# Transformer block with grouped-query attention and routed plus shared experts

A Trainium2 kernel in Tile, and a series of changes to it. Each change is traced through the code, then its result is given.

The main loop runs 128 steps of `k`, 16 for each of eight sequences, and each step scores, weighs and mixes attention for one unit while later stages of earlier sequences are fitted in through `side`. Output projection reads `wo` tiles in `whole` for sequences outside `CROSSED`; inside it, `straight` and `across` multiply by weight sets that `make_sets` derives once, stores in `ws_d` and `wc_d`, and `load_set` brings back. The expert stage gathers token rows, runs gate, up and down products, and adds the results into the DRAM buffer `y_d`, whose rows from `ET_ROWS` on the generator `zeros` clears beforehand. Generators such as `make_sets`, `zeros`, `route` and `experts` advance by `next` calls at fixed steps, so the order in code follows from counting those calls. Tile supplies the semaphores and slots, and `manual_schedule` names PE, DVE, Activation, Pool and SP.

## The inputs

The reference program's inputs, by name, type and shape:

~~~text
L0_attn_x: float32 [8, 512, 256]
L0_attn_wq: float32 [256, 2048]
L0_attn_bq: float32 [2048]
L0_attn_wkv: float32 [256, 1024]
L0_attn_bkv: float32 [1024]
L0_attn_wo: float32 [2048, 256]
L0_ffn_gate_w: float32 [64, 256]
L0_ffn_w_gate: float32 [64, 256, 176]
L0_ffn_w_up: float32 [64, 256, 176]
L0_ffn_w_down: float32 [64, 176, 256]
L0_ffn_sh_gate: float32 [352, 256]
L0_ffn_sh_up: float32 [352, 256]
L0_ffn_sh_down: float32 [256, 352]
~~~

## The kernel

This version passes the check below. Parts that the changes do not touch are left out, as marked.

~~~python
import itertools
import math
from contextlib import ExitStack
import concourse.bass as bass
import concourse.tile as tile
from concourse import mybir
from concourse._compat import with_exitstack
from concourse.bass import ds, ts
from concourse.masks import make_identity
F32 = mybir.dt.float32
U32 = mybir.dt.uint32
I32 = mybir.dt.int32
BF16 = mybir.dt.bfloat16
AF = mybir.ActivationFunctionType
ALU = mybir.AluOpType
AX = mybir.AxisListType
P = 128
B, T, E = 8, 512, 256
NT = B * T
NI = T // P
BS = 32
HALF = P // 2
NB = 5
NC = E // P
G, QPG, D = 4, 4, 128
NH = G * QPG
NX, F, TOPK, CAP = 64, 176, 6, 64
FC = F // 2
NM = NX // 2
FSH = 2 * F
SH_CHUNKS = [(0, 128), (128, 128), (256, 96)]
EPS = 1e-5
NEG = -3.0e38
BIG = 3.0e38
ROW = E + NX
WARM = 14
EARLY = 5
ET_ROWS = EARLY * T
LROW = ROW + NX
TH = T // 2
JOINED_FROM, JOINED_TO = 2, (EARLY + 1) * G
CROSSED = range(1, B - 1)
@with_exitstack
def sandwich_kernel(ctx, tc, x, wq, bq_t, wkv, bk_t, bv, wo, gate_wt, w_gate, w_up, w_down,
                    sh_gate_t, sh_up_t, sh_down_t, pe_t, out):
    nc = tc.nc
    PSUM = bass.MemoryType.PSUM
    const = ctx.enter_context(tc.tile_pool(name="const", bufs=1))
    dram = ctx.enter_context(tc.tile_pool(name="dram", bufs=1, space=bass.MemoryType.DRAM))
    small = ctx.enter_context(tc.tile_pool(name="small", bufs=4))
    ps_s = ctx.enter_context(tc.tile_pool(name="ps_s", bufs=3, space=PSUM))
    ps_m = ctx.enter_context(tc.tile_pool(name="ps_m", bufs=3, space=PSUM))
    ps_o = ctx.enter_context(tc.tile_pool(name="ps_o", bufs=1, space=PSUM))
    ex_d = [dram.tile([P, QPG, NB * HALF], F32, tag=f"ex{n}_d", name=f"ex{n}_d") for n in range(2)]
    exr_d = [dram.tile([P, NI, NC * NI * BS], F32, tag=f"exr{n}_d", name=f"exr{n}_d") for n in range(2)]
    x1_d = dram.tile([NT, E], F32, tag="x1_d", name="x1_d")
    xg_d = dram.tile([ET_ROWS + 1, ROW], F32, tag="xg_d", name="xg_d")
    y_d = dram.tile([2 * (ET_ROWS + CAP), E], F32, tag="y_d", name="y_d")
    lxg_d = dram.tile([NT - ET_ROWS, LROW], F32, tag="lxg_d", name="lxg_d")
    ly_d = dram.tile([NT - ET_ROWS, E], F32, tag="ly_d", name="ly_d")
    ws_d = [dram.tile([P, 3, 2, P], F32, tag=f"ws{g}_d", name=f"ws{g}_d") for g in range(G)]
    wc_d = [dram.tile([P, 4, 2, P], F32, tag=f"wc{g}_d", name=f"wc{g}_d") for g in range(G)]
    def bank(shape, name):
        return ps_m.tile(shape, F32, tag="m", name=name)
    ident = const.tile([P, P], F32, tag="ident", name="ident")
    make_identity(nc, ident)
    mhalf = const.tile([P, NI], F32, tag="mhalf", name="mhalf")
    nc.gpsimd.memset(mhalf, -0.5)
    mhalf_abs = const.tile([P, NI], F32, tag="mhalf_abs", name="mhalf_abs")
    nc.gpsimd.memset(mhalf_abs, 0.5)
    def norm_scales(tiles, name, order=range(NI)):
        n = len(tiles)
        st = small.tile([P, n, 6], F32, tag="st", name=f"st_{name}")
# ... lines 74 to 76 left out
    def scales_of(st, n, name):
        mv = small.tile([P, n, 2], F32, tag="mv", name=f"mv_{name}")
        for i in range(n):
            nc.vector.bn_aggr(mv[:, i, :], st[:, i, :])
        ve = small.tile([P, n], F32, tag="ve", name=f"ve_{name}")
        nc.vector.tensor_scalar_add(ve, mv[:, :, 1], EPS)
        rs = small.tile([P, n], F32, tag="rs", name=f"rs_{name}")
        nc.gpsimd.tensor_tensor(rs, ve, mhalf[:, :n], ALU.pow)
        return mv, rs
    def shifts(mv, rs, name):
        shift = small.tile([P, NI], F32, tag="shift", name=f"shift_{name}")
        nc.vector.scalar_tensor_tensor(shift, mv[:, :, 0], -1.0, rs, ALU.mult, ALU.mult)
        return shift
    def scale_on_act(dst, src, rs, shift, i):
        nc.scalar.activation(dst, src, AF.Identity, bias=shift[:, i : i + 1], scale=rs[:, i : i + 1])
    def tiles_of(t):
        return [t[:, i, :] for i in range(NI)]
    def rows_of(d, first):
        return d[first : first + T, :].rearrange("(i p) e -> p i e", p=P)
    def normalize(dst, src, mv, rs, i):
        nc.vector.tensor_scalar(dst, src, mv[:, i, 0:1], rs[:, i : i + 1], ALU.subtract, ALU.mult)
    def on_act(dst, src):
        nc.scalar.copy(dst, src)
    def on_dve(dst, src):
        nc.vector.tensor_copy(dst, src)
    def transpose_rows(dst, rows, name):
        for c in range(NC):
            pt = ps_s.tile([P, T], F32, tag="s", name=f"pt_{name}_{c}")
# ... lines 105 to 117 left out
    def in_order(xt, c):
        return xt[:, c, :] if len(xt.shape) == 3 else xt[:, :, c, :, :].rearrange("p a i t -> p i a t")
    def as_taken(out, xt):
        return out if len(xt.shape) == 3 else out.rearrange("p (i a t) -> p i a t", i=NI, a=NI)
    with ExitStack() as part:
        def pool(name, bufs):
            return part.enter_context(tc.tile_pool(name=name, bufs=bufs))
# ... lines 125 to 128 left out
        ET = mybir.EngineType
        order = ExitStack()
        order.enter_context(tc.manual_schedule(engines={ET.PE, ET.DVE, ET.Activation, ET.Pool, ET.SP}))
        def load(ap, shape, name):
            t = wpool.tile(shape, F32, tag=name, name=name)
            nc.sync.dma_start(out=t, in_=ap)
            return t
        def load_x(b):
            t = p2.tile([P, NI, E], F32, tag="x", name=f"x_{b}")
# ... lines 138 to 145 left out
        warm = ps_s.tile([P, T], F32, tag="s", name="warm")
        for n in range(WARM):
            nc.tensor.matmul(warm[:, :P], lhsT=ident, rhs=ident, start=True, stop=True)
        wkv_sb = wpool.tile([P, NC, G, 2, D], F32, tag="wkv_sb", name="wkv_sb")
        for c in range(NC):
            (nc.sync, nc.scalar)[c].dma_start(out=wkv_sb[:, c], in_=wkv[ts(c, P), :].rearrange("p (g k d) -> p g k d", g=G, k=2))
        wq_first = wpool.tile([P, NC, QPG * D], F32, tag="wq_sb0", name="wq_sb0")
        nc.scalar.dma_start(out=wq_first, in_=wq[:, : QPG * D].rearrange("(c p) n -> p c n", p=P))
        bk_sb = load(bk_t, [D, G], "bk_sb")
        bq_sb = load(bq_t, [D, NH], "bq_sb")
        pe_sb = load(pe_t, [D, T], "pe_sb")
        bv_sb = load(bv.rearrange("(g d) -> d g", d=D), [D, G], "bv_sb")
        wq_sb = [wq_first] + [load(wq[:, ts(g, QPG * D)].rearrange("(c p) n -> p c n", p=P), [P, NC, QPG * D],
                                   f"wq_sb{g}") for g in range(1, G)]
        whole = {}
        def load_whole(n):
            t = whole[n] = wpool.tile([D, QPG, E], F32, tag="wc", name=f"wo_{n}")
            nc.sync.dma_start(out=t, in_=wo.rearrange("(h d) e -> d h e", d=D)[:, ts(n % G, QPG), :])
        load_whole(0)
        partial = wpool.tile([P, 2, 7, P], F32, tag="partial", name="partial")
        sg_sb, su_sb = [wpool.tile([P, NC, FSH + NX // 2], F32, tag=name, name=name) for name in ("sg_sb", "su_sb")]
        for half, (t, w) in enumerate(((sg_sb, sh_gate_t), (su_sb, sh_up_t))):
            nc.sync.dma_start(out=t[:, :, :FSH], in_=w.rearrange("(c p) n -> p c n", p=P))
            nc.sync.dma_start(out=t[:, :, FSH:],
                              in_=gate_wt.rearrange("(c p) n -> p c n", p=P)[:, :, ts(half, NX // 2)])
        sd_sb = wpool.tile([P, len(SH_CHUNKS), E], F32, tag="sd_sb", name="sd_sb")
        for n, (f0, fw) in enumerate(SH_CHUNKS):
            nc.sync.dma_start(out=sd_sb[:fw, n, :], in_=sh_down_t[ds(f0, fw), :])
        mask = wpool.tile([P, T], F32, tag="mask", name="mask")
        nc.gpsimd.memset(mask, 0.0)
        for h in range(QPG):
            square = mask[ts(h, BS), T - BS :]
            nc.gpsimd.affine_select(out=square, in_=square, pattern=[[-1, BS]], compare_op=ALU.is_ge,
                                    fill=NEG, base=0, channel_multiplier=1)
        weighed = [wpool.tile([P, NB + 1, NI, 2, BS], F32, tag=f"e{at}", name=f"e{at}") for at in range(2)]
        identb = wpool.tile([P, P], BF16, tag="identb", name="identb")
        nc.vector.tensor_copy(identb, ident)
        sorting = p3.tile([P, 2 * (CAP + T // 2) + T // 2], F32, tag="wgu_late", name="sorting", bufs=1)
        keyrow = sorting[:, 2 * (CAP + T // 2) :]
        offs = wpool.tile([P, 1], F32, tag="offs", name="offs")
        own = wpool.tile([P, 1], F32, tag="own", name="own")
        ones = wpool.tile([P, P], BF16, tag="ones", name="ones")
        upto = wpool.tile([P, P], BF16, tag="upto", name="upto")
        places = wpool.tile([P, CAP], F32, tag="places", name="places")
        turn = wpool.tile([1, NM], F32, tag="turn", name="turn")
# ... lines 191 to 208 left out
        def zeros():
            zero = p1.tile([P, ROW], F32, tag="hid", name="zero")
            nc.gpsimd.memset(zero, 0.0)
            nc.sync.dma_start(out=xg_d[ET_ROWS : ET_ROWS + 1, :], in_=zero[0:1, :])
            nc.sync.dma_start(out=y_d[ET_ROWS : ET_ROWS + CAP, :], in_=zero[:CAP, :E])
            yield
            for r in range(ET_ROWS + CAP, 2 * (ET_ROWS + CAP), P):
                n = min(P, 2 * (ET_ROWS + CAP) - r)
                nc.sync.dma_start(out=y_d[r : r + n, :], in_=zero[:n, :E])
                yield
        NK = B * NH
        seqs = {}
        live = {}
        po = {}
        def prepare(b):
            s = seqs[b] = {"kt": {}, "v": {}}
            def rows():
                s["x"] = load_x(b) if b else x_first
            def scales():
                s["scales"] = norm_scales(tiles_of(s["x"]), f"a{b}")
            def normal():
                mv, rs = s.pop("scales")
                s["xn"] = p1.tile([P, NI, E], F32, tag="xn", name=f"xn_{b}")
                for i in range(NI):
                    normalize(s["xn"][:, i, :], s["x"][:, i, :], mv, rs, i)
            def turn():
                if 0 < b <= EARLY + 1:
                    blocks = p1.tile([P, NI, NC, NI, BS], F32, tag="y", name=f"xb_a{b}")
                    def rows():
                        s["rows"] = p1.tile([P, NI, NC, NI, BS], F32, tag="y", name=f"xr_a{b}")
                        return s["rows"]
                    exchange_rows(rows, s["xn"], blocks, exr_d[0])
                    return
                s["xnt"] = p2.tile([P, NC, T], F32, tag="xnt", name=f"xnt_{b}")
                transpose_rows(s["xnt"], s["xn"], f"a{b}")
            def sort():
                s["xnt"] = p2.tile([P, NC, T], F32, tag="xnt", name=f"xnt_{b}")
                for c in range(NC):
                    nc.gpsimd.tensor_copy(as_taken(s["xnt"][:, c, :], s["rows"]), in_order(s["rows"], c))
            yield rows
            yield scales
            yield normal
            yield turn
            if 0 < b <= EARLY + 1:
                yield sort
        def keys(b, g):
# ... lines 255 to 258 left out
            kt = s["kt"][g] = p2.tile([D, T], F32, tag="kt", name=f"kt_{b}_{g}")
            nc.vector.scalar_tensor_tensor(kt, pk, bk_sb[:, g : g + 1], pe_sb, ALU.add, ALU.add)
        def values(b, g, n):
            s = seqs[b]
            if n == 0:
                s["v"][g] = p2.tile([P, NI, D], F32, tag="v", name=f"v_{b}_{g}")
            pv = bank([P, 2, D], f"pv_{b}_{g}_{n}")
            for i in range(2):
                for c in range(NC):
                    nc.tensor.matmul(pv[:, i, :], lhsT=s["xnt"][:, c, ts(2 * n + i, P)], rhs=wkv_sb[:, c, g, 1, :],
                                     start=c == 0, stop=c == NC - 1, skip_group_check=True)
            on_act(s["v"][g][:, ts(n, 2), :], pv)
# ... lines 271 to 280 left out
        def units_of(k):
            b, n = divmod(k, NH)
            g, m = divmod(n, NI)
            return b, g, m, ((NI * 2 - 1 - m, NB + 1), (m, 2))
        def key_blocks(n):
            return n // 2 + 1
        halves = {}
        def queries(k):
            half, pair = divmod(k, 2)
            b, n = divmod(half, 2 * G)
            g, inner = divmod(n, 2)
            cols = slice(1, 3) if inner else slice(0, NI, 3)
            if not pair:
                halves[half] = p2.tile([D, 2 * NI, QPG, BS], F32, tag="qt", name=f"qt_{half}")
            pq = bank([P, 2, 2, P], f"pq_{k}")
            for n in range(2):
                for c in range(NC):
                    nc.tensor.matmul(pq[:, n, :, :], lhsT=wq_sb[g][:, c, ts(2 * pair + n, D)],
                                     rhs=seqs[b]["xnt"][:, c, :].rearrange("p (u v) -> p u v", v=P)[:, cols, :],
                                     start=c == 0, stop=c == NC - 1, skip_group_check=True)
            for n in range(2):
                h = 2 * pair + n
                nc.vector.scalar_tensor_tensor(
                    halves[half][:, :, h, :].rearrange("d (u r) t -> d u r t", u=2),
                    pq[:, n, :, :].rearrange("d u (r t) -> d u r t", t=BS), bq_sb[:, g * QPG + h : g * QPG + h + 1],
                    pe_sb.rearrange("d (u r t) -> d u r t", u=NI, t=BS)[:, cols, :, :], ALU.add, ALU.add)
        joined = {}
        def join_heads(g):
            t = p3.tile([P, 4, 2, D], F32, tag="wgu" if g >= 2 else "wd", name=f"heads_{g}")
            w = wq_sb[g].rearrange("p c (n k d) -> p c k n d", k=2, d=D)
            nc.gpsimd.tensor_add(t[:, 0], w[:, 0, 1], w[:, 1, 1])
            nc.gpsimd.tensor_sub(t[:, 1], t[:, 0], w[:, 0, 0])
            nc.gpsimd.tensor_sub(t[:, 2], w[:, 0, 0], w[:, 0, 1])
            nc.gpsimd.tensor_sub(t[:, 3], w[:, 1, 0], t[:, 1])
            joined[g] = t
        def sides_of(t, c):
            tiles = t[:, c, :].rearrange("p (u v) -> p u v", v=P)
            return tiles[:, 1:3, :], tiles[:, 0:NI:3, :]
        def join_rows(b):
            (x11, x12), (x21, x22) = [sides_of(seqs[b]["xnt"], c) for c in range(NC)]
            if "rows" not in joined:
                joined["rows"] = p3.tile([P, 4, 2, P], F32, tag="wd_late", name="rows_joined", bufs=1)
# ... lines 323 to 328 left out
        def in_pairs(k):
            return k % 2 == 0 and JOINED_FROM <= k // QPG + 1 < JOINED_TO
        def product(out, factor, first=False, last=False):
            nc.tensor.matmul(out, lhsT=factor[0], rhs=factor[1], start=first, stop=last, skip_group_check=True)
        def ask(k):
            group, pair = k // QPG + 1, k % QPG // 2
            b, g = divmod(group, G)
            if pair == 0:
                for half in (2 * group, 2 * group + 1):
                    halves[half] = p2.tile([D, 2 * NI, QPG, BS], F32, tag="qt" if group % 2 else "rows",
# ... lines 339 to 353 left out
            l["r"] = r = [p3.tile([D, 2, P], F32, tag=tag, name=f"{tag}_{k}") for tag in ("gxt", "ht")]
# ... lines 355 to 358 left out
        def total(l, n, u, bank_):
            def blocks(t):
                return t.rearrange("d u (r t) -> d (u r) t", t=BS)
            nc.vector.scalar_tensor_tensor(l["out"][n][u], blocks(bank_), l["bias"][n], blocks(l["r"][u]),
                                           ALU.add, ALU.add)
        def ask_sum(k):
            l = asked[k]
            nc.vector.tensor_add(l["r"][0], l["back"][:, 0], l["r"][0])
# ... lines 367 to 371 left out
        def ask_rest(k):
            l = asked[k]
            third = ps_s.tile([P, 2, P], F32, tag="s", name=f"third_{k}")
            product(third, l["f"][3], first=True, last=True)
            total(l, 0, 1, third)
        def ask_fourth(k):
            l = asked[k]
            product(l["back"][:, 1], l["f"][4], last=True)
        def answer_fourth(k):
            l = asked.pop(k)
            total(l, 1, 0, l["back"][:, 1])
        by_rows = {}
        def rows_at(k):
            flat = p2.tile([P, NB * 2 * P], F32, tag="rows", name=f"by_rows_{k}")
# ... lines 386 to 391 left out
        def rows_of_scores(k, q):
            u, r = q // 2, 1 - q % 2
            n, end = units_of(k)[3][u]
            return u, r, 2 * n + r, end
# ... lines 396 to 401 left out
        def scores(k, q):
            b, g, m, _ = units_of(k)
            if k not in live:
                live[k] = {"least": small.tile([P, NI], F32, tag="least", name=f"least_{k}"),
                           "total": small.tile([P, NI], F32, tag="total", name=f"total_{k}")}
# ... lines 407 to 409 left out
            psc = ps_s.tile([P, T], F32, tag="s", name=f"psc_{k}_{q}")
# ... lines 411 to 419 left out
        def weigh(k):
            l = live[k]
            recip = small.tile([P, NI], F32, tag="recip", name=f"recip_{k}")
            nc.vector.reciprocal(recip, l["total"])
            engine = nc.gpsimd if k < NK - 1 else nc.vector
            for q in range(NI):
                e = blocks_of(k, q)
                engine.tensor_scalar(e, e, recip[:, q : q + 1], 1.0, ALU.mult, ALU.mult)
        def placed(k):
            first = 0
            for n, end in units_of(k)[3]:
                count = key_blocks(n)
                yield n, end, first, count
                first += count
        def turned(k):
            eb = p2.tile([P, NI, NB, 2, BS], F32, tag="eb", name=f"eb_{k}")
# ... lines 436 to 445 left out
            l["et"] = p2.tile([P, QPG, NB, HALF], F32, tag="et", name=f"et_{k}")
# ... lines 447 to 449 left out
        def turned_at_once(k, evictions=(on_act, on_dve) * 2):
            l = live[k]
            et = l["et"] = p2.tile([P, QPG, NB, HALF], F32, tag="et", name=f"et_{k}")
# ... lines 453 to 455 left out
            for n in range(0, len(terms), NI):
                some = terms[n : n + NI]
                pt = ps_s.tile([P, NI, QPG, BS], F32, tag="s", name=f"pe_{k}_{n}")
                for at, e in enumerate(some):
                    nc.tensor.transpose(pt[:, at, :, :].rearrange("p h t -> p (h t)"), e, ident)
                evictions[n // NI](rows[:, n : n + len(some), :, :], pt[:, : len(some), :, :])
        def mix(k):
            b, g, m, _ = units_of(k)
            et = live.pop(k)["et"]
            pav = [bank([P, QPG, 2, HALF], f"pav_{k}")] * 2
            if k == NK - 1:
                pav[1] = bank([P, QPG, 2, HALF], f"pav_{k}_1")
            for n, _, first, count in placed(k):
                for j in range(count):
                    nc.tensor.matmul(pav[n // NI][:, :, n % 2, :], lhsT=seqs[b]["v"][g][:, j, :], rhs=et[:, :, first + j, :],
                                     start=j == 0, stop=j == count - 1, skip_group_check=True)
            if k % 2 == 0:
                tag = "ac" if b == B - 1 and k % 4 else "ao"
                results[k // 2] = p2.tile([D, 2, QPG, P], F32, tag=tag, name=f"ao_{k}", bufs=1)
            bias = bv_sb[:, g : g + 1]
            for n, _, _, _ in placed(k):
                ao = results[k // 2][:, tiles_at(k // 2).index(n // 2), :, ts(n % 2, HALF)]
                if k == NK - 1 and n < NI:
                    nc.vector.tensor_scalar_add(ao, pav[n // NI][:, :, n % 2, :], bias)
                else:
                    nc.scalar.activation(ao, pav[n // NI][:, :, n % 2, :], AF.Identity, bias=bias)
        results = {}
        def tiles_at(j):
            return (1, 2) if j % 2 else (0, 3)
        def project(j, i):
            b, n = divmod(j, 2 * G)
            if n == 0 and i == 0:
                po[b] = [ps_o.tile([P, 2, E], F32, tag=f"o{n}", name=f"po_{b}_{n}") for n in range(2)]
            ao = results[j][:, tiles_at(j).index(i)]
            for h in range(QPG):
                nc.tensor.matmul(po[b][i // 2][:, i % 2, :], lhsT=ao[:, h, :], rhs=whole[j // 2][:, h, :],
                                 start=n == 0 and h == 0, stop=n // 2 == G - 1 and h == QPG - 1, skip_group_check=True)
        crossed, outs, sets = {}, {}, {}
        def blocks_of_whole(t):
            return t.rearrange("d (n k) (u e) -> d k u n e", k=2, u=2)
        def make_sets(g):
            w = blocks_of_whole(whole[g])
            t = p1.tile([P, 4, 2, P], F32, tag="xt2", name=f"sets_{g}")
            for k in range(2):
                nc.scalar.dma_start(out=ws_d[g][:, k], in_=w[:, k, 0])
            nc.scalar.dma_start(out=wc_d[g][:, 0], in_=w[:, 1, 1])
            nc.gpsimd.tensor_sub(t[:, 0], w[:, 0, 1], w[:, 0, 0])
            nc.gpsimd.tensor_sub(t[:, 1], w[:, 1, 1], t[:, 0])
            yield
            nc.gpsimd.tensor_sub(t[:, 2], w[:, 1, 1], w[:, 0, 1])
            nc.gpsimd.tensor_sub(t[:, 3], w[:, 1, 0], t[:, 1])
            yield
            nc.scalar.dma_start(out=wc_d[g][:, 1:], in_=t[:, :3])
            nc.scalar.dma_start(out=ws_d[g][:, 2], in_=t[:, 3])
            yield
        def load_set(n, which):
            d, count = (ws_d, wc_d)[which][n % G], (3, 4)[which]
            if n % 2 and n < (EARLY + 1) * G - 1:
                homes = [((p3, "gx"), (p3, "gx"), (p3, "gx")), ((p3, "dd"), (p3, "dd"), (p3, "dd"), (p2, "gt"))][which]
                tiles = []
                for k, (q, tag) in enumerate(homes):
                    t = q.tile([P, 2, P], F32, tag=tag, name=f"set{which}_{n}_{k}", bufs=3 if q is p3 else 1)
                    nc.sync.dma_start(out=t.rearrange("p n e -> p (n e)"), in_=d[:, k].rearrange("p n e -> p (n e)"))
                    tiles.append(t)
            else:
                t = wpool.tile([P, count, 2, P], F32, tag=("ws", "wc")[which], name=f"set{which}_{n}")
                nc.sync.dma_start(out=t.rearrange("p k n e -> p (k n e)"), in_=d.rearrange("p k n e -> p (k n e)"))
                tiles = [t[:, k] for k in range(count)]
            sets[n, which] = tiles
        def sides_of_results(j):
            (x11, x12), (x21, x22) = [[results[j][:, u].rearrange("d (n k) q -> d k n q", k=2)[:, k] for k in range(2)]
                                      for u in range(2)]
            return x11, x12, x21, x22
        def cross(j):
            x11, x12, x21, x22 = sides_of_results(j)
            t = crossed[j] = p2.tile([D, 4, 2, P], F32, tag="ac", name=f"crossed_{j}", bufs=1)
            nc.gpsimd.tensor_add(t[:, 1], x21, x22)
            nc.gpsimd.tensor_sub(t[:, 2], t[:, 1], x11)
            nc.gpsimd.tensor_sub(t[:, 3], x11, x21)
            nc.gpsimd.tensor_sub(t[:, 0], x12, t[:, 2])
        def multiply(j, factors, name, tag):
            bank_ = ps_o.tile([P, len(factors[0]), P], F32, tag=tag, name=f"{name}_{j}")
            for pair in range(2):
                for n, (a, w) in enumerate(factors[pair]):
                    nc.tensor.matmul(bank_[:, n, :], lhsT=a, rhs=w, start=pair == 0 and n == 0,
                                     stop=pair == 1 and n == len(factors[0]) - 1, skip_group_check=True)
            return bank_
        def straight(j):
            x11, x12, _, x22 = sides_of_results(j)
            w = sets[j // 2, 0]
            po[j, 0] = multiply(j, [[(x[:, n], w[k][:, n]) for k, x in enumerate((x11, x12, x22))] for n in range(2)],
                                "ps", "o0")
        def across(j):
            w, t = sets[j // 2, 1], crossed.pop(j)
            po[j, 1] = multiply(j, [[(t[:, k, n], w[k][:, n]) for k in range(4)] for n in range(2)], "pc", "o1")
        def add_up(j, part):
            b, n = divmod(j, 2 * G)
            sums, bank_ = partial[:, n % 2, (0, 3)[part] : (3, 7)[part], :], po.pop((j, part))
            if n < 2:
                on_act(sums, bank_)
            else:
                nc.vector.tensor_add(sums, bank_, sums)
        def combine(b, odd):
            t = partial[:, odd]
            if not odd:
                outs[b] = p1.tile([P, NI, E], F32, tag="xn", name=f"o_{b}")
# ... lines 562 to 584 left out
        def projections_before(k):
            j, odd, b, n, last = projected(k)
            if b in CROSSED and not odd:
                cross(j)
# ... lines 589 to 597 left out
        def projections_end(k):
            j, odd, b, n, last = projected(k)
            if b in CROSSED:
                if last and not odd:
                    add_up(j, 1)
                if n == 2 * G - 2 and odd:
                    combine(b, 0)
        keyed = [None]
        def keys_at(b):
            return sorting[:, ts(b % 2, CAP + T // 2)]
# ... lines 608 to 614 left out
        def route(b, xg, l):
# ... lines 616 to 619 left out
            most = small.tile([P, NI], F32, tag="most", name=f"most_{b}")
            nc.vector.tensor_reduce(most, pg, AX.X, ALU.max, negate=True)
            sc = p1.tile([P, NI, NX], F32, tag="sc", name=f"sc_{b}")
            total = small.tile([P, NI], F32, tag="gtotal", name=f"gtotal_{b}")
# ... lines 624 to 627 left out
            recip = small.tile([P, NI], F32, tag="grecip", name=f"grecip_{b}")
            nc.vector.reciprocal(recip, total)
            top = small.tile([P, NI, 8], F32, tag="top", name=f"top_{b}")
            left = p1.tile([P, NI, NX], F32, tag="sc", name=f"left_{b}")
# ... lines 632 to 640 left out
            chosen = p1.tile([P, NI, NX], BF16, tag="chosen", name=f"chosen_{b}")
            nc.vector.tensor_scalar(chosen, left, 0.0, None, ALU.is_lt)
            if b >= EARLY:
# ... lines 644 to 651 left out
                at = table["places"] = p1.tile([P, NI, NX], F32, tag="sc", name=f"places_{b}")
                nc.vector.tensor_add(at, pp[:, :NI, :], base.unsqueeze(1).to_broadcast([P, NI, NX]))
                nc.vector.tensor_mul(at, at, chosen)
                if b + 1 < B:
                    table["base"] = p1.tile([P, NX], F32, tag="base", name=f"base_{b + 1}", bufs=2)
# ... lines 657 to 676 left out
        def tables():
            room = p2.tile([P, T], F32, tag="gt", name="tables", bufs=1)
# ... lines 679 to 698 left out
            idx = p1.tile([P, NM, 2], U32, tag="idx", name="idx")
# ... lines 700 to 702 left out
        def free_slots():
            first, both = table["first"], table["room"][:NX, : 2 * CAP]
            nc.vector.tensor_scalar(both[:, :CAP], first, 0.0, None, ALU.is_gt)
            taken = p1.tile([NX, 1], F32, tag="taken", name="taken_sum")
# ... lines 707 to 710 left out
            room = p1.tile([NX, 1], F32, tag="room", name="room")
# ... lines 712 to 716 left out
            table["base"] = p1.tile([P, NX], F32, tag="base", name=f"base_{EARLY}", bufs=2)
# ... lines 718 to 731 left out
            work = table["work"] = p1.tile([1, 1 + NM], I32, tag="work", name="work")
# ... lines 733 to 736 left out
        def start_pair(m):
            l = pairs[m] = {"m": m}
            l["gx"] = p3.tile([P, ROW], F32, tag="gx", name=f"gx_{m}", bufs=3)
# ... lines 740 to 742 left out
        def load_gate_up(key):
            l, queue = pairs[key], nc.sync if key == "late" else nc.scalar
            m = l["m"]
            l["wgu"] = p3.tile([P, 2, 2, 2, F], F32, name=f"wgu_{key}", **l.get("wgu_at", {"tag": "wgu"}))
# ... lines 747 to 749 left out
        def load_down(key):
            l, queue = pairs[key], nc.sync if key == "late" else nc.scalar
            m = l["m"]
            l["wd"] = p3.tile([FC, 2, 2, E], F32, name=f"wd_{key}", **l.get("wd_at", {"tag": "wd"}))
            queue.dma_start(out=l["wd"].rearrange("p e c h -> p e (c h)"),
                            in_=w_down[ds(m * 2, 2)].rearrange("e (p c) h -> p e (c h)", p=FC))
        def turn_rows(key):
            l = pairs[key]
            pt = ps_s.tile([P, 2, P], F32, tag="s", name=f"ptx_{key}")
# ... lines 759 to 761 left out
            l["gxt"] = p3.tile([P, 2, P], F32, tag="gxt", name=f"gxt_{key}")
            on_dve(l["gxt"], pt)
            l["gw"] = p3.tile([P, 2], F32, tag="gw", name=f"gw_{key}", bufs=4)
            nc.vector.tensor_copy(l["gw"], l["gx"][:, E + 2 * key : E + 2 * key + 2])
        def gate_up(key):
# ... lines 767 to 772 left out
            l["hid"] = p3.tile([P, F], F32, tag="xhid", name=f"hid_{key}")
# ... lines 774 to 780 left out
        def turn_hidden(key):
            l = pairs[key]
            pt = ps_s.tile([P, 2, P], F32, tag="s", name=f"pth_{key}")
# ... lines 784 to 786 left out
            l["ht"] = p3.tile([FC, 2, P], F32, tag="ht", name=f"ht_{key}")
            on_dve(l["ht"], pt[:FC])
        def down(key):
# ... lines 790 to 795 left out
            dd = l["dd"] = p3.tile([P, E], F32, tag="dd", name=f"dd_{key}", bufs=3)
# ... lines 797 to 802 left out
        def scatter(m):
            nc.gpsimd.indirect_dma_start(
                out=y_d[:, :], out_offset=bass.IndirectOffsetOnAxis(ap=table["idx"][:, m, 1:2], axis=0),
                in_=pairs.pop(m)["dd"], in_offset=None, compute_op=ALU.add)
        def marks(m, scores, places_, name, pool, tag):
            at = small.tile([P, 2, NI, 2], F32, tag="at", name=f"at_{name}")
            for n, t in enumerate((places_, scores)):
                nc.vector.tensor_copy(at[:, n, :, :], t[:, :, ds(m * 2, 2)])
            t = pool.tile([P, 2, NI, 2, CAP], F32, tag=tag, name=f"marks_{name}")
# ... lines 812 to 816 left out
        def gather(key, parts):
            pt = ps_s.tile([P, 2, P], F32, tag="s", name=f"ptx_{key}")
# ... lines 819 to 823 left out
            gxt = pairs[key]["gxt"] = p3.tile([P, 2, P], F32, tag="gxt", name=f"gxt_{key}")
            on_dve(gxt, pt)
        def turn_scores(marked, name, pool, tag, bufs=None):
            pt = ps_s.tile([P, T], F32, tag="s", name=f"pgt_{name}")
            for i in range(NI):
                nc.tensor.transpose(pt[:, ts(i, P)], marked[:, i, :], ident)
            gt = pool.tile([P, T], F32, tag=tag, name=f"gt_{name}", bufs=bufs)
            on_act(gt, pt)
            return gt
        def experts():
            yield from tables()
            yield
            later = free_slots()
            for m in range(NM + 5):
                if m < NM:
                    start_pair(m)
                for behind_, step in ((5, down), (3, gate_up), (4, turn_hidden), (1, load_gate_up), (3, load_down)):
                    if 0 <= m - behind_ < NM:
                        step(m - behind_)
                yield
                if 0 <= m - 3 < NM:
                    gate_up_hidden(m - 3)
                if 0 <= m - 5 < NM:
                    scatter(m - 5)
                if 0 <= m - 2 < NM:
                    turn_rows(m - 2)
                if m >= 2:
                    next(later, None)
                if m == NM + 4:
                    pairs["all"] = True
                yield
        def output(b, y, x1):
            mv, rs = norm_scales(tiles_of(y), f"y{b}")
            shift = small.tile([P, NI], F32, tag="shift", name=f"shift_y{b}")
# ... lines 858 to 867 left out
        def finish(b, tags):
            ys = [q.tile([P, NI, E], F32, tag=tag, name=f"y{n}_{b}") for n, (q, tag) in enumerate(tags[:2])]
# ... lines 870 to 877 left out
        def residual(b, q, tag):
            x1 = q.tile([P, NI, E], F32, tag=tag, name=f"x1_{b}")
            nc.sync.dma_start(out=x1, in_=rows_of(x1_d, b * T))
            return x1
        def shared(b, xt2, l, tags="mmmmmm"):
            hid = p1.tile([P, len(SH_CHUNKS), T], F32, tag="hid", name=f"hid_{b}")
            tags, todo = iter(tags), {}
            def part(py, n, tiles=range(NI)):
                fw = SH_CHUNKS[n][1]
                for i in tiles:
                    nc.tensor.matmul(py[i // 2][:, i % 2, :], lhsT=hid[:fw, n, ts(i, P)], rhs=sd_sb[:fw, n, :],
                                     start=n == 2 and i % 2 == 0, stop=False, skip_group_check=True)
            def late(py):
                l["y"] = p1.tile([P, NI, E], F32, tag="y", name=f"y_{b}")
# ... lines 892 to 898 left out
            for n, (f0, fw) in reversed(list(enumerate(SH_CHUNKS))):
                mw = min(P, fw + NX // 2)
                pgu = []
                for w_sb, name in ((sg_sb, "psg"), (su_sb, "psu")):
                    tag = next(tags)
                    pp = (bank([P, T], f"{name}_{b}_{n}") if tag == "m" else
                          ps_s.tile([P, T], F32, tag=tag, name=f"{name}_{b}_{n}"))
# ... lines 906 to 909 left out
                gs = (p2.tile([P, T], F32, tag="qt", name=f"gs_{b}_{n}") if b == B - 2 and n == 0 else
                      p2.tile([P, T], F32, tag="gs", name=f"gs_{b}_{n}", bufs=1))
                if b < B - 1:
                    nc.scalar.activation(gs[:fw, :], pgu[0][:fw, :], AF.Tanh, scale=0.5)
                if fw < P:
                    l["lg"] = p1.tile([NX, T], F32, tag="y", name=f"lg_{b}")
# ... lines 916 to 919 left out
                def hidden(n=n, fw=fw, gs=gs, pgu=pgu):
                    nc.vector.scalar_tensor_tensor(gs[:fw, :], gs[:fw, :], 1.0, pgu[0][:fw, :], ALU.add, ALU.mult)
                    nc.vector.scalar_tensor_tensor(hid[:fw, n, :], gs[:fw, :], 0.5, pgu[1][:fw, :], ALU.mult, ALU.mult)
# ... lines 923 to 929 left out
            def products(i, py, first, last):
                for n, (f0, fw) in enumerate(SH_CHUNKS):
                    nc.tensor.matmul(py, lhsT=hid[:fw, n, ts(i, P)], rhs=sd_sb[:fw, n, :], start=first and n == 0,
                                     stop=last and n == len(SH_CHUNKS) - 1, skip_group_check=True)
            y = l["y"] = p1.tile([P, NI, E], F32, tag="y", name=f"y_{b}")
# ... lines 935 to 946 left out
        def feed_forward(b):
            xt, sums = seqs[b]["x"], po.pop(b, None)
            l = {}
            def copies():
# ... lines 951 to 954 left out
                l["o"] = p1.tile([P, NI, E], F32, tag="xn", name=f"o_{b}")
                for n in range(2):
                    nc.scalar.copy(l["o"][:, ts(n, 2), :], sums[n])
            def scales(src, name):
                l["scales"] = norm_scales(tiles_of(src), f"{name}{b}")
# ... lines 960 to 969 left out
            def store():
                (nc.scalar if b < EARLY else nc.sync).dma_start(out=rows_of(x1_d, b * T), in_=xt)
            def rows():
                mv, rs = l.pop("scales")
                l["xg"] = p1.tile([P, NI, ROW], F32, tag="xg", name=f"xg_{b}")
# ... lines 975 to 980 left out
            def turn():
                if b < EARLY - 1:
                    l["xt2"] = p1.tile([P, NI, NC, NI, BS], F32, tag="xt2", name=f"xt2_{b}")
                    blocks = p1.tile([P, NI, NC, NI, BS], F32, tag="xn", name=f"xb_f{b}")
                    exchange_rows(lambda: l["xt2"], l["xg"], blocks, exr_d[1])
                    return
                l["xt2"] = p1.tile([P, NC, T], F32, tag="xt2", name=f"xt2_{b}")
                transpose_rows(l["xt2"], l["xg"], f"f{b}")
            def gate():
                l["r"] = route(b, l["xg"], l)
                next(l["r"])
            def shared_gate():
                l["f"] = shared(b, l["xt2"], l, "mmmmss" if b == B - 2 else "msmsms")
                next(l["f"])
            def go(which, n=1):
                return lambda: [next(l[which]) for _ in range(n)]
            steps = {
                "2D": copies, "3M": lambda: scales(l["o"], "o"), "4A": residual_sums,
                "5M": lambda: scales(xt, "f"), "5B": store, "6A": rows,
                "6M": turn, "7A": shared_gate, "7B": go("f"), "8A": gate,
                "8D": go("r"), "9D": go("r"),
            }
            def choice_behind(steps):
                choose, then = steps.pop("8D"), steps.get("9A", lambda: None)
                return steps | {"9A": lambda: (choose(), then())}
            if b == B - 2:
                steps["6D"] = steps.pop("6M")
            if b < B - 2:
                steps |= {"9A": go("f"), "9B": go("f"), "11A": go("f"), "11B": go("f")}
            if b < EARLY:
                steps |= {"10A": go("r"), "10D": go("r", 2),
                          "11D": go("r", 2), "12A": go("f"), "12D": go("r", 2), "13A": go("f"), "13D": go("r", 2)}
                steps["7M"], steps["7D"] = steps.pop("7A"), steps.pop("7B")
                if b == EARLY - 1:
                    steps["6D"] = steps.pop("6M")
                    return choice_behind(steps)
                steps = choice_behind(steps)
                return {
                    f"{int(at[:-1]) + (int(at[:-1]) > 6)}{at[-1]}": step for at, step in steps.items()}
            def mark():
                l["marks"] = marks(table["m"], l["xg"][:, :, E:ROW], table["places"], b, p1, "y")
            def gather_rows():
                gather("late", [(l["xg"], l["marks"][0])])
                l["gt"] = turn_scores(l.pop("marks")[1], b, *((p1, "xn") if b == EARLY else (p2, "gt", 1)))
            def begin_output():
                x1 = residual(b, p1, "xn") if b == EARLY else xt
                l["out"] = output(b, l["y"], x1)
                next(l["out"])
            def down_late():
                down("late")
                l["dd"] = pairs["late"]["dd"]
# ... lines 1032 to 1041 left out
        def last_part(before):
# ... lines 1043 to 1048 left out
            xt2 = p2.tile([P, NC, T], F32, tag="rows", name=f"xt2_{b}")
            st = small.tile([P, NI, 6], F32, tag="st", name=f"st_f{b}")
# ... lines 1051 to 1055 left out
            py6 = [ps_o.tile([P, 2, E], F32, tag=f"o{n}", name=f"py_{b - 1}_{n}") for n in range(2)]
# ... lines 1057 to 1060 left out
            xg = p1.tile([P, NI, ROW], F32, tag="xg", name=f"xg_{b}")
# ... lines 1062 to 1089 left out
            py = l["py"] = [ps_o.tile([P, 2, E], F32, tag=f"o{n}", name=f"py_{b}_{n}") for n in range(2)]
# ... lines 1091 to 1104 left out
        def last_output(py, x1):
            b = B - 1
            root = small.tile([P, NI], F32, tag="root", name="root_first")
            nc.scalar.sqrt(root, mhalf_abs)
            st = small.tile([P, NI, 6], F32, tag="st", name=f"st_y{b}")
            mv = small.tile([P, NI, 2], F32, tag="mv", name=f"mv_y{b}")
# ... lines 1111 to 1114 left out
            ve = small.tile([P, NI], F32, tag="ve", name=f"ve_y{b}")
            nc.vector.tensor_scalar_add(ve, mv[:, :, 1], EPS)
            root = small.tile([P, NI], F32, tag="root", name=f"root_y{b}")
            nc.scalar.sqrt(root, ve)
            down = small.tile([P, NI], F32, tag="shift", name=f"down_y{b}")
            nc.vector.tensor_scalar_mul(down, mv[:, :, 0], -1.0)
            y = p2.tile([P, NI, E], F32, tag="xnt", name=f"y_{b}")
# ... lines 1122 to 1125 left out
            rs = small.tile([P, NI], F32, tag="rs", name=f"rs_y{b}")
# ... lines 1127 to 1131 left out
        EARLY_TAGS = [(p3, "wgu"), (p3, "wd")]
        FINISHED_AT = (1, 2, 5, 6, 8)
        def finish_early():
            rows = [finish(b, EARLY_TAGS + [[(p1, "xn"), (p2, "xnt")][b % 2]]) for b in range(EARLY)]
            def at(n, mixed):
                for b, first in reversed(list(enumerate(FINISHED_AT))):
                    if first <= n <= first + 3 if mixed else n in (first, first + 2):
                        next(rows[b])
            return at
# ... lines 1141 to 1151 left out
        values(0, 0, 1)
        behind, ahead, making = {}, iter(()), iter(())
        loads = {}
        for n in range(CROSSED[0] * G, (CROSSED[-1] + 1) * G):
            if n >= (EARLY + 1) * G - 1:
                at = (NI * n + 2, NI * n + 3)
            else:
                at = [n // G * NH + first for first in ((0, 2), (4, 5), (8, 11), (12, 13))[n % G]]
            for which, first in enumerate(at):
                loads.setdefault(first, []).append((n, which))
        routed, zeroing = experts(), zeros()
        twice, finishing = False, 0
        FIRST_FREE = (EARLY + 1) * NH + 6
        def side(s, place):
            behind.pop(f"{s}{place}", lambda: None)()
        for k in range(NK):
            b, s = divmod(k, NH)
            active = k >= EARLY * NH + 14
            if k == NK - 5:
                rows_at(NK - 2)
                rows_at(NK - 1)
            scores(k, 3)
            scores(k, 2)
# ... lines 1175 to 1186 left out
            if in_pairs(k - 2):
                answer_fourth(k - 2)
            quiet = in_pairs(k) and not (b and s in ((10, 12) if b < EARLY else (12,)))
            if quiet:
                projections(k)
                ask(k)
            if k == NK - 1:
                projections(k)
                turned_at_once(k - 1, (on_dve,) * NI)
# ... lines 1196 to 1198 left out
            if b <= EARLY and s == 7:
                next(ahead)()
            side(s, "A")
            if k < NK - 1 and not quiet:
                projections(k)
            side(s, "B")
            asked_for = {2: (4, 5), 3: (6,), 4: (7,)}.get(k, (k + 2,) if JOINED_TO * QPG <= k + 2 < NK else ())
            if active and s == 3:
                for q in asked_for:
                    queries(q)
                asked_for = ()
            if active and not finishing:
                next(routed, None)
            if s == 9 and b <= EARLY + 1:
                next(ahead)()
# ... lines 1214 to 1232 left out
            if b <= EARLY and s == 8:
                next(ahead)()
            if active and not finishing:
                next(routed, None)
            for _ in range((0, 0, 1, 1, 1, 1, 0, 0, 0, 0, 0, 0, 2, 2, 2, 2, 2, 2, 2, 2, 2, 1, 1)[k] if k < NH + 7 else 0):
                next(zeroing, None)
            if k in (1, 4, 7, 10):
                join_heads({1: 2, 4: 3, 7: 0, 10: 1}[k])
            if k == 2 or s == 11 and b < EARLY:
                join_rows(b + 1 if s == 11 else 0)
            if k == FIRST_FREE:
                work = table["work"]
                table["rest"] = nc.values_load(work[0:1, 0:1], min_val=0, max_val=NM - 1)
                table["m"] = nc.values_load(work[0:1, 1:2], (ET.DVE, ET.SP), min_val=0, max_val=NM - 1)
                pairs["late"] = {"m": table["m"], "wgu_at": {"tag": "wgu_late", "bufs": 1},
                                 "wd_at": {"tag": "wd_late", "bufs": 1}}
                load_gate_up("late")
            if k == FIRST_FREE + 2:
# ... lines 1251 to 1254 left out
            if k % NI == 0 and 1 <= k // NI <= G:
                making = make_sets(k // NI - 1)
            next(making, None)
            for n, which in loads.get(k, ()):
                load_set(n, which)
            if k % NI == 2 and k // NI and k // NH not in CROSSED:
                load_whole(k // NI)
# ... lines 1262 to 1264 left out
            if s in ((6, 8, 9) if b == EARLY + 1 else (10,) if b <= EARLY else ()):
                next(ahead)()
            if k not in (2, 3):
                group_step(k)
            twice = active and k > EARLY * NH + NH
            if twice and not finishing:
                next(routed, None)
            if finishing:
                finish_at(k - finishing, False)
# ... lines 1274 to 1284 left out
        with tc.For_i(0, table["rest"], 1) as n:
# ... lines 1286 to 1290 left out
            for b in range(EARLY, B):
                q, tag = [(p1, "hid"), (wpool, "e0"), (wpool, "e1")][b - EARLY]
                xg = q.tile([P, NI, LROW], F32, tag=tag, name=f"rest_xg_{b}")
# ... lines 1294 to 1306 left out
            for b in range(EARLY, B - 1):
                y = p2.tile([P, NI, E], F32, tag="xnt", name=f"rest_y_{b}")
# ... lines 1309 to 1326 left out
def kernel(**inputs):
# ... lines 1328 to 1351 left out
    for name, v in ins.items():
        v = np.ascontiguousarray(v)
        arrays[f"in_{name}"] = v
        args.append(nc.dram_tensor(f"in_{name}", v.shape, mybir.dt.from_np(v.dtype), kind="ExternalInput").ap())
    args.append(nc.dram_tensor("out_dram", (NT, E), F32, kind="ExternalOutput").ap())
# ... lines 1357 to 1361 left out
~~~

## The check

Each version is built for the chip and then run in the instruction-level simulator with its race detector on. The run must end, and the outputs must be finite and agree with the reference within bounds. A version can fail by a data race (a PSUM bank conflict among them), a semaphore race, a deadlock, NaN or inf, wrong values, a read of memory that it has not written, or a refusal by the build. The simulator fills memory that was never written with NaN and refuses most reads of bytes that still belong to an earlier tile. Tile gives a tile its slot at its first write; tiles of one tag take their slots in the order in which the code first writes them, while other ready work may be reordered; a deadlock over slots is found when the kernel is built.

## Change 1, to the kernel above

This one passes the check and is taken as given; some later changes start from it.

~~~diff
--- before.py
+++ after.py
@@ -160,7 +160,7 @@
         whole = {}
         def load_whole(n):
             t = whole[n] = wpool.tile([D, QPG, E], F32, tag="wc", name=f"wo_{n}")
-            nc.sync.dma_start(out=t, in_=wo.rearrange("(h d) e -> d h e", d=D)[:, ts(n % G, QPG), :])
+            nc.scalar.dma_start(out=t, in_=wo.rearrange("(h d) e -> d h e", d=D)[:, ts(n % G, QPG), :])
         load_whole(0)
         partial = wpool.tile([P, 2, 7, P], F32, tag="partial", name="partial")
         sg_sb, su_sb = [wpool.tile([P, NC, FSH + NX // 2], F32, tag=name, name=name) for name in ("sg_sb", "su_sb")]
@@ -508,20 +508,10 @@
             nc.scalar.dma_start(out=wc_d[g][:, 1:], in_=t[:, :3])
             nc.scalar.dma_start(out=ws_d[g][:, 2], in_=t[:, 3])
             yield
-        def load_set(n, which):
-            d, count = (ws_d, wc_d)[which][n % G], (3, 4)[which]
-            if n % 2 and n < (EARLY + 1) * G - 1:
-                homes = [((p3, "gx"), (p3, "gx"), (p3, "gx")), ((p3, "dd"), (p3, "dd"), (p3, "dd"), (p2, "gt"))][which]
-                tiles = []
-                for k, (q, tag) in enumerate(homes):
-                    t = q.tile([P, 2, P], F32, tag=tag, name=f"set{which}_{n}_{k}", bufs=3 if q is p3 else 1)
-                    nc.sync.dma_start(out=t.rearrange("p n e -> p (n e)"), in_=d[:, k].rearrange("p n e -> p (n e)"))
-                    tiles.append(t)
-            else:
-                t = wpool.tile([P, count, 2, P], F32, tag=("ws", "wc")[which], name=f"set{which}_{n}")
-                nc.sync.dma_start(out=t.rearrange("p k n e -> p (k n e)"), in_=d.rearrange("p k n e -> p (k n e)"))
-                tiles = [t[:, k] for k in range(count)]
-            sets[n, which] = tiles
+        def load_set(n, d, name):
+            t = wpool.tile(list(d[0].shape), F32, tag=name, name=f"{name}_{n}")
+            nc.scalar.dma_start(out=t.rearrange("p k n e -> p (k n e)"), in_=d[n % G].rearrange("p k n e -> p (k n e)"))
+            sets.setdefault(n, {})[name] = t
         def sides_of_results(j):
             (x11, x12), (x21, x22) = [[results[j][:, u].rearrange("d (n k) q -> d k n q", k=2)[:, k] for k in range(2)]
                                       for u in range(2)]
@@ -542,12 +532,12 @@
             return bank_
         def straight(j):
             x11, x12, _, x22 = sides_of_results(j)
-            w = sets[j // 2, 0]
-            po[j, 0] = multiply(j, [[(x[:, n], w[k][:, n]) for k, x in enumerate((x11, x12, x22))] for n in range(2)],
+            w = sets[j // 2]["ws"]
+            po[j, 0] = multiply(j, [[(x[:, n], w[:, k, n]) for k, x in enumerate((x11, x12, x22))] for n in range(2)],
                                 "ps", "o0")
         def across(j):
-            w, t = sets[j // 2, 1], crossed.pop(j)
-            po[j, 1] = multiply(j, [[(t[:, k, n], w[k][:, n]) for k in range(4)] for n in range(2)], "pc", "o1")
+            w, t = sets[j // 2]["wc"], crossed.pop(j)
+            po[j, 1] = multiply(j, [[(t[:, k, n], w[:, k, n]) for k in range(4)] for n in range(2)], "pc", "o1")
         def add_up(j, part):
             b, n = divmod(j, 2 * G)
             sums, bank_ = partial[:, n % 2, (0, 3)[part] : (3, 7)[part], :], po.pop((j, part))
@@ -1151,14 +1141,12 @@
         values(0, 0, 0)
         values(0, 0, 1)
         behind, ahead, making = {}, iter(()), iter(())
-        loads = {}
-        for n in range(CROSSED[0] * G, (CROSSED[-1] + 1) * G):
-            if n >= (EARLY + 1) * G - 1:
-                at = (NI * n + 2, NI * n + 3)
-            else:
-                at = [n // G * NH + first for first in ((0, 2), (4, 5), (8, 11), (12, 13))[n % G]]
-            for which, first in enumerate(at):
-                loads.setdefault(first, []).append((n, which))
+        def load_sets(k):
+            n, step = divmod(k, NI)
+            if step == 3 and (n // G) in CROSSED:
+                load_set(n, ws_d, "ws")
+            if step == 0 and n and (n - 1) // G in CROSSED:
+                load_set(n - 1, wc_d, "wc")
         routed, zeroing = experts(), zeros()
         twice, finishing = False, 0
         FIRST_FREE = (EARLY + 1) * NH + 6
@@ -1196,6 +1184,7 @@
             if k < 2:
                 queries(k + 2)
             weigh(k)
+            load_sets(k)
             if b <= EARLY and s == 7:
                 next(ahead)()
             side(s, "A")
@@ -1255,8 +1244,6 @@
             if k % NI == 0 and 1 <= k // NI <= G:
                 making = make_sets(k // NI - 1)
             next(making, None)
-            for n, which in loads.get(k, ()):
-                load_set(n, which)
             if k % NI == 2 and k // NI and k // NH not in CROSSED:
                 load_whole(k // NI)
             side(s, "D")
~~~

## Change 2, to the kernel above

This one passes the check and is taken as given; a later change starts from it.

~~~diff
--- before.py
+++ after.py
@@ -212,9 +212,22 @@
             nc.sync.dma_start(out=xg_d[ET_ROWS : ET_ROWS + 1, :], in_=zero[0:1, :])
             nc.sync.dma_start(out=y_d[ET_ROWS : ET_ROWS + CAP, :], in_=zero[:CAP, :E])
             yield
-            for r in range(ET_ROWS + CAP, 2 * (ET_ROWS + CAP), P):
-                n = min(P, 2 * (ET_ROWS + CAP) - r)
-                nc.sync.dma_start(out=y_d[r : r + n, :], in_=zero[:n, :E])
+            zero = p3.tile([P, F], F32, tag="xhid", name="zero_rest")
+            nc.gpsimd.memset(zero, 0.0)
+            yield
+            rest = y_d[ET_ROWS + CAP :, :].rearrange("r e -> (r e)")
+            size = rest.shape[0]
+            first = 0
+            while first < size:
+                n = min(2, (size - first) // (P * F))
+                if n:
+                    nc.sync.dma_start(out=rest[first : first + P * n * F].rearrange("(p n f) -> p n f", p=P, n=n),
+                                      in_=zero.unsqueeze(1).to_broadcast([P, n, F]))
+                    first += P * n * F
+                else:
+                    n = (size - first) // P
+                    nc.sync.dma_start(out=rest[first : first + P * n].rearrange("(p f) -> p f", p=P), in_=zero[:, :n])
+                    first += P * n
                 yield
         NK = B * NH
         seqs = {}
@@ -501,7 +514,6 @@
             nc.scalar.dma_start(out=wc_d[g][:, 0], in_=w[:, 1, 1])
             nc.gpsimd.tensor_sub(t[:, 0], w[:, 0, 1], w[:, 0, 0])
             nc.gpsimd.tensor_sub(t[:, 1], w[:, 1, 1], t[:, 0])
-            yield
             nc.gpsimd.tensor_sub(t[:, 2], w[:, 1, 1], w[:, 0, 1])
             nc.gpsimd.tensor_sub(t[:, 3], w[:, 1, 0], t[:, 1])
             yield
@@ -1009,7 +1021,8 @@
                 steps |= {"9A": go("f"), "9B": go("f"), "11A": go("f"), "11B": go("f")}
             if b < EARLY:
                 steps |= {"10A": go("r"), "10D": go("r", 2),
-                          "11D": go("r", 2), "12A": go("f"), "12D": go("r", 2), "13A": go("f"), "13D": go("r", 2)}
+                          "11D": go("r"), "12A": go("f"), "12B": go("r"), "12D": go("r", 2), "13A": go("f"),
+                          "13D": go("r", 2)}
                 steps["7M"], steps["7D"] = steps.pop("7A"), steps.pop("7B")
                 if b == EARLY - 1:
                     steps["6D"] = steps.pop("6M")
@@ -1156,7 +1169,7 @@
             if n >= (EARLY + 1) * G - 1:
                 at = (NI * n + 2, NI * n + 3)
             else:
-                at = [n // G * NH + first for first in ((0, 2), (4, 5), (8, 11), (12, 13))[n % G]]
+                at = [n // G * NH + first for first in ((0, 1 if n > G else 2), (4, 8), (11, 12), (13, 14))[n % G]]
             for which, first in enumerate(at):
                 loads.setdefault(first, []).append((n, which))
         routed, zeroing = experts(), zeros()
@@ -1234,7 +1247,7 @@
                 next(ahead)()
             if active and not finishing:
                 next(routed, None)
-            for _ in range((0, 0, 1, 1, 1, 1, 0, 0, 0, 0, 0, 0, 2, 2, 2, 2, 2, 2, 2, 2, 2, 1, 1)[k] if k < NH + 7 else 0):
+            if k in (2, NH) or 1 <= b < EARLY and s >= 11:
                 next(zeroing, None)
             if k in (1, 4, 7, 10):
                 join_heads({1: 2, 4: 3, 7: 0, 10: 1}[k])
@@ -1257,7 +1270,7 @@
             next(making, None)
             for n, which in loads.get(k, ()):
                 load_set(n, which)
-            if k % NI == 2 and k // NI and k // NH not in CROSSED:
+            if k % NI == (2 if b else 3) and k // NI and b not in CROSSED:
                 load_whole(k // NI)
             side(s, "D")
             if s == 6 and b == EARLY + 1:
~~~

## Change 3, on top of change 1

~~~diff
--- before.py
+++ after.py
@@ -505,6 +505,10 @@
             nc.gpsimd.tensor_sub(t[:, 2], w[:, 1, 1], w[:, 0, 1])
             nc.gpsimd.tensor_sub(t[:, 3], w[:, 1, 0], t[:, 1])
             yield
+            for k in range(2):
+                nc.scalar.dma_start(out=ws_d[g][:, k], in_=w[:, k, 0])
+            nc.scalar.dma_start(out=wc_d[g][:, 0], in_=w[:, 1, 1])
+            yield
             nc.scalar.dma_start(out=wc_d[g][:, 1:], in_=t[:, :3])
             nc.scalar.dma_start(out=ws_d[g][:, 2], in_=t[:, 3])
             yield
~~~

The change makes `make_sets` issue its three copies from `whole[g]` into `ws_d` and `wc_d` a second time, in a new step before the copies of `t`. Two things are to be checked: whether `whole[g]` still owns its `wc` slot when the second copies read it, and whether the later steps of `make_sets` all run before `load_set` reads `ws_d[g]` and `wc_d[g]`.

`make_sets(g)` is created at `k = 4 * (g + 1)`, and `next(making, None)` runs once per iteration. Steps one and two fall at that `k` and the next; the new copies of `w` fall at `k` = 6, 10, 14 and 18. At the first three, `load_whole(k // NI)` stands below `next(making, None)`, so the copies come in code before the tile that replaces `whole[g]`. After 18, slot `wc` is next written by `load_set` at `k` = 20. The copies therefore read an owned tile and rewrite equal bytes.

The copies of `t` move to `k` = 7, 11, 15 and 19. `making` is replaced only one iteration later, so four calls run all four steps. `load_sets` first reads `ws_d[g]` at `k = 19 + 4 * g` and `wc_d[g]` one iteration after, twelve or more iterations later.

On `nc.scalar` the copies of `t` now follow `load_whole`, or, for `g` = 3, the `load_set` of `ws_d[0]` at `k` = 19, which needs none of them. Slot `xt2` is next written by subtractions that need that very load, or, after `g` = 3, by `xt2_0` at `k` = 23. No circle forms.

Verdict: it passes the check.

Result: the version passed the check.

## Change 4, on top of change 1

~~~diff
--- before.py
+++ after.py
@@ -496,9 +496,6 @@
         def make_sets(g):
             w = blocks_of_whole(whole[g])
             t = p1.tile([P, 4, 2, P], F32, tag="xt2", name=f"sets_{g}")
-            for k in range(2):
-                nc.scalar.dma_start(out=ws_d[g][:, k], in_=w[:, k, 0])
-            nc.scalar.dma_start(out=wc_d[g][:, 0], in_=w[:, 1, 1])
             nc.gpsimd.tensor_sub(t[:, 0], w[:, 0, 1], w[:, 0, 0])
             nc.gpsimd.tensor_sub(t[:, 1], w[:, 1, 1], t[:, 0])
             yield
~~~

The change removes from `make_sets` the three DMAs that copy blocks of `whole[g]` into `ws_d[g]` and `wc_d[g]`. Two things are to be checked: whether the remaining reads of `whole[g]` precede the next write to its `wc` slot, and whether every part of `ws_d[g]` and `wc_d[g]` that `load_set` reads has been written.

What still reads `whole[g]` in `make_sets` is four `nc.gpsimd.tensor_sub` calls, two at `k = 4 * (g + 1)` and two in the next iteration. The next write to slot `wc` is `load_whole(k // NI)` at `k` = 6, 10 and 14 for the first three groups, and `load_set` at `k` = 20 for the fourth, whose subtractions fall at 16 and 17. The remaining reads come first in code, so this place holds.

`ws_d[g]` has shape `[P, 3, 2, P]`. Its remaining write is `out=ws_d[g][:, 2]`, one block of three; blocks 0 and 1 came only from the removed loop. `wc_d[g]` keeps `out=wc_d[g][:, 1:]` and loses block 0 of four.

`load_set` copies the whole of `d[n % G]`. Its first call is at `k` = 19, where `divmod(k, NI)` gives `n` = 4 and `step` = 3, so it reads all of `ws_d[0]`. Two thirds of that buffer was never written and holds NaN. The hole in `wc_d[0]` is a second fault, met later, since its load comes at `k` = 20.

Verdict: it produces NaN or inf.

Result: the version produced NaN or inf.

~~~text
NonfiniteError: ws0_d_81 has 65536 nan elements, 66.66666666666666%
~~~

## Change 5, on top of change 1

~~~diff
--- before.py
+++ after.py
@@ -1241,6 +1241,8 @@
             if s == 2 and b:
                 behind = feed_forward(b - 1)
             projections_end(k)
+            if k % NI == 2 and k // NI and k // NH not in CROSSED:
+                load_whole(k // NI)
             if k % NI == 0 and 1 <= k // NI <= G:
                 making = make_sets(k // NI - 1)
             next(making, None)
~~~

The change adds a second call of `load_whole(k // NI)`, under the same condition as the existing one and ahead of `next(making)`. Two things are to be checked: whether all readers of the tile in slot `wc` before it, `make_sets` included, come in code ahead of the added load, and whether `project` and `make_sets` read only the tile that the later load leaves in `whole`.

The condition holds at `k` = 6, 10, 14 and at 114, 118, 122, 126. `make_sets(g)` reads `whole[g]` in its first two steps, at `k = 4 * (g + 1)` and one iteration later, so for `g` of 0 to 2 both precede the added load. Its third step, at 6, 10 and 14, reads only `t`. Between the two `load_whole` calls no line calls `project` or `across`, so the outgoing tile has the same readers ahead of both.

The Trainium skill's page "DMA: Bandwidth & Descriptors" puts a DMA's semaphore wait on the issuing sequencer, so the copies of `t` now stand behind the added load. What waits for them is slot `xt2`, next written by subtractions that need `whole[g + 1]`, and far later set loads. The outgoing tile's readers need neither, so no circle closes.

Each call makes a new tile and rebinds `whole[n]`. The first has no reader, so its slot frees once its DMA has ended. `make_sets` looks up `whole[g]` at its first `next`, two iterations after the second call, and `project` also finds the second tile.

Verdict: it passes the check.

Result: the version passed the check.

## Change 6, on top of change 2

~~~diff
--- before.py
+++ after.py
@@ -1247,7 +1247,7 @@
                 next(ahead)()
             if active and not finishing:
                 next(routed, None)
-            if k in (2, NH) or 1 <= b < EARLY and s >= 11:
+            if k in (2, NH) or 1 <= b < EARLY - 1 and s >= 11:
                 next(zeroing, None)
             if k in (1, 4, 7, 10):
                 join_heads({1: 2, 4: 3, 7: 0, 10: 1}[k])
~~~

The change narrows the range of sequences in which `next(zeroing)` is called at `s >= 11`, from `b < EARLY` to `b < EARLY - 1`. Two things are to be checked: whether `zero_rest` holds its `xhid` slot until its last DMA has read it, and whether the remaining calls carry `zeros` through its last DMA, so that every row of `y_d` is written before it is added to or read.

`zero_rest` is first written in the second step of `zeros`, at `k = NH`, and its DMAs follow in later steps. The other printed tile of tag `xhid` is `hid_{key}` in `gate_up`, reached through `experts`, which advances only from `k` = 94 on. The DMAs that are issued come before that, so the slot holds.

The rest of `y_d` is 2624 rows of 256, or 671,744 elements. One pass with `n` = 2 covers 45,056: fourteen passes cover 630,784, one pass with `n` = 1 brings `first` to 653,312, and a sixteenth must write the last 18,432. With the opening step and the memset step, `zeros` needs 18 calls.

The condition gives one call at `k` = 2, one at 16, and five in each of sequences 1, 2 and 3: 17 calls. The sixteenth DMA is never issued, and rows 5176 to 5247 of `y_d` stay unwritten. The first eight are token rows of the second half, ahead of its 64 spare rows. `scatter` adds into `y_d` with `compute_op=ALU.add`, which cannot clear NaN, so reading these rows yields NaN.

Verdict: it produces NaN or inf.

Result: the version produced NaN or inf.

~~~text
NonfiniteError: y_d_78 has 2048 nan elements, 1.5625%
~~~
